# A change to a kernel

A Trainium2 kernel in raw Bass. Each change is traced through the code before it is run; then its result is given, and at the end why.

## The inputs

From the reference program:

~~~python
kernel_name = 'mk_decoder_postln_d2_seqx_r8_97b760'
~~~

The reference program's inputs, by name, type and shape:

~~~text
x: float32 [32, 128, 128]
ctx_512: float32 [32, 128, 64]
L0_attn_Wq: float32 [4096, 128]
L0_attn_bq: float32 [4096]
L0_attn_Wk: float32 [512, 128]
L0_attn_bk: float32 [512]
L0_attn_Wv: float32 [512, 128]
L0_attn_bv: float32 [512]
L0_attn_Wo: float32 [128, 4096]
L0_attn_bo: float32 [128]
L0_attn_sinks: float32 [64]
L0_xattn_ln1_g: float32 [128]
L0_xattn_ln1_b: float32 [128]
L0_xattn_ln2_g: float32 [128]
L0_xattn_ln2_b: float32 [128]
L0_xattn_a1_wq: float32 [16, 128, 32]
L0_xattn_a1_wk: float32 [16, 128, 32]
L0_xattn_a1_wv: float32 [16, 128, 32]
L0_xattn_a1_li1_w: float32 [512, 128]
L0_xattn_a1_li1_b: float32 [128]
L0_xattn_a1_lnx_g: float32 [128]
L0_xattn_a1_lnx_b: float32 [128]
L0_xattn_a1_lny_g: float32 [128]
L0_xattn_a1_lny_b: float32 [128]
L0_xattn_a1_ln3_g: float32 [128]
L0_xattn_a1_ln3_b: float32 [128]
L0_xattn_a1_li2_w: float32 [128, 512]
L0_xattn_a1_li2_b: float32 [512]
L0_xattn_a1_li3_w: float32 [512, 128]
L0_xattn_a1_li3_b: float32 [128]
L0_xattn_a2_wq: float32 [16, 128, 32]
L0_xattn_a2_wk: float32 [16, 64, 32]
L0_xattn_a2_wv: float32 [16, 64, 32]
L0_xattn_a2_li1_w: float32 [512, 128]
L0_xattn_a2_li1_b: float32 [128]
L0_xattn_a2_lnx_g: float32 [128]
L0_xattn_a2_lnx_b: float32 [128]
L0_xattn_a2_lny_g: float32 [64]
L0_xattn_a2_lny_b: float32 [64]
L0_xattn_a2_ln3_g: float32 [128]
L0_xattn_a2_ln3_b: float32 [128]
L0_xattn_a2_li2_w: float32 [128, 512]
L0_xattn_a2_li2_b: float32 [512]
L0_xattn_a2_li3_w: float32 [512, 128]
L0_xattn_a2_li3_b: float32 [128]
L0_ffn_gate_w: float32 [8, 128]
L0_ffn_w1: float32 [8, 512, 128]
L0_ffn_w2: float32 [8, 128, 512]
L0_ffn_w3: float32 [8, 512, 128]
L1_attn_in_proj_weight: float32 [384, 128]
L1_attn_in_proj_bias: float32 [384]
L1_attn_rel_k_table: float32 [33, 8]
L1_attn_rel_v_table: float32 [33, 8]
L1_attn_out_w: float32 [128, 128]
L1_attn_out_b: float32 [128]
L1_xattn_Wq: float32 [128, 128]
L1_xattn_bq: float32 [128]
L1_xattn_Wk: float32 [64, 128]
L1_xattn_bk: float32 [128]
L1_xattn_Wv: float32 [64, 128]
L1_xattn_bv: float32 [128]
L1_xattn_Wo: float32 [128, 128]
L1_xattn_bo: float32 [128]
L1_ffn_W1: float32 [128, 512]
L1_ffn_b1: float32 [512]
L1_ffn_quantum_phases: float32 [512]
L1_ffn_quantum_weights_real: float32 [512]
L1_ffn_quantum_weights_imag: float32 [512]
L1_ffn_W2: float32 [512, 128]
L1_ffn_b2: float32 [128]
~~~

## The kernel

This version passes the check below. Parts that the changes do not touch are left out, as marked.

~~~python
from contextlib import ExitStack
import concourse.bass as bass
from concourse import mybir
from concourse.alu_op_type import AluOpType as ALU
ACT = mybir.ActivationFunctionType
X_AXIS = mybir.AxisListType.X
F32 = mybir.dt.float32
BF16 = mybir.dt.bfloat16
NB = 32
S = 128
DM = 128
# ... lines 12 to 18 stand in the diff
        return
    eng.wait_ge(sem, value)
def count(b, per, add):
    return b * per + add
def back(b, n, per):
    return (b, n) if n >= 0 else (b - 1, n + per)
def early(b):
    return isinstance(b, int) and b < 2
def late(b):
    return isinstance(b, int) and b + 2 >= NB
# ... lines 29 to 32 left out
        for par in (0, 1):
# ... lines 34 to 40 left out
def spread(row, parts=128):
    n = row.shape[0]
    return row.rearrange("(a n) -> a n", a=1).broadcast_to([parts, n])
class Norm:
    def __init__(self, g, name, per, ctx):
# ... lines 46 to 69 left out
class Globals:
    def __init__(self, nc, t, ctx):
        self.nc, self.t, self.ctx, self.phase = nc, t, ctx, None
        sb = self.sb
        self.ident = sb("ident", [128, 128], F32)
# ... lines 75 to 89 left out
    def sb(self, name, shape, dt=F32, ctx=None):
        return (ctx or self.ctx).enter_context(self.nc.sbuf_tensor(name, shape, dt))
    def sem(self, name):
        sem = (self.phase or self.ctx).enter_context(self.nc.semaphore(name))
        if self.phase:
            self.phase_sems.append(sem)
        return sem
# ... lines 97 to 110 left out
    def banks(self, names, ctx):
        return [ctx.enter_context(self.nc.psum_tensor(n, [128, BANK], F32)) for n in names]
class Area:
    def __init__(self, tile):
        self.whole, self.used = tile, 0
    def take(self, width):
        first, self.used = self.used, self.used + width
        assert self.used <= self.whole.shape[1]
        return self.whole[:, first:self.used]
class Weights:
    def __init__(self, g, name, area):
        self.g, self.name, self.loads, self.tiles, self.area = g, name, [], {}, area
        self.loaded = g.sem(name + "weights_loaded")
    def tile(self, key, shape, src, where=None):
        tile = self.area.take(shape[1])
        self.tiles[key] = tile
        self.loads.append((tile if where is None else where(tile), src))
        return tile
# ... lines 129 to 136 left out
def declare_weights(g):
# ... lines 138 to 141 left out
    chunks = lambda tile: tile[:, :].rearrange("p (c n) -> p c n", n=DM)
    rows = lambda m: m.rearrange("(c p) n -> p c n", p=128)
# ... lines 144 to 147 left out
        w.tile("wv", [128, 512], t[src + "wv"], lambda x: x[0:dy, :])
        w.tile("wo", [128, 4 * DM], rows(t[src + "li1_w"]), chunks)
        w.tile("bo", [128, DM], spread(t[src + "li1_b"]), lambda x: x[:, :])
# ... lines 151 to 165 left out
def declare_later_weights(g):
    t = g.t
    area = Area(g.weights_area)
    chunks = lambda tile: tile[:, :].rearrange("p (c n) -> p c n", n=DM)
    rows = lambda m: m.rearrange("(c p) n -> p c n", p=128)
# ... lines 171 to 174 left out
    w.tile("b2", [128, DM], spread(t["L1_ffn_b2"]), lambda x: x[:, :])
# ... lines 176 to 179 left out
    for name, shape in (("wq", [128, 128]), ("wq_rep", [128, 512]), ("wk_rep", [128, 512]), ("wv", [128, 128]), ("wo", [128, 128]), ("keys", [128, 16 * 63]),
                        ("values", [128, 32 * 32]), ("bq", [128, 1]), ("bv", [128, 1]), ("bq_rep", [128, 4]), ("bk_rep", [128, 4]),
                        ("own_scaled", [128, 128]), ("own", [128, 128]), ("row_head", [128, 4]), ("row_position", [128, 4])):
        w.tile(name, shape, t["L1_attn_" + name], lambda x: x[:, :])
    w.tile("bo", [128, DM], spread(t["L1_attn_out_b"]), lambda x: x[:, :])
# ... lines 185 to 194 stand in the diff
    nc = g.nc
    steps = g.sem("setup_steps")
    ctx_loaded = g.sem("context_loaded")
    with nc.Block() as block:
# ... lines 199 to 203 left out
        def _(pool):
            pool.memset(g.eps[:, :], EPS).then_inc(steps, 1)
            pool.memset(g.minus_half[:, :], -0.5).then_inc(steps, 1)
            pool.memset(g.ident[:, :], 0.0).then_inc(steps, 1)
# ... lines 208 to 214 left out
def self_attention(g):
    nc, t = g.nc, g.t
    H, HK, HD, G4 = 64, 8, 64, 4
    NG = H // G4
    NP = NG // 2
    XL, XW = 2, NB // 2
    NCH = H * HD // 128
    SCALE = HD ** -0.5
    with ExitStack() as ctx:
        sb = lambda name, shape, dt=F32: g.sb("a_" + name, shape, dt, ctx)
        wq = sb("wq", [128, H * HD])
        wk2 = sb("wk2", [128, HK * 128])
        wv = sb("wv", [128, HK * HD])
        wo = sb("wo", [128, NCH * DM])
        bq = sb("bq", [128, NCH])
        bk2 = sb("bk2", [128, HK])
        bv = sb("bv", [128, HK * HD])
        bo = sb("bo", [128, DM])
# ... lines 233 to 237 left out
        kT = sb("kT", [128, 2, HK * S])
        v = sb("v", [128, 2, HK * HD])
        qT = sb("qT", [128, 2, 4 * S])
        ex, probs = sb("ex", [128, 2, G4 * S]), sb("probs", [128, 2, G4 * S])
        probsT = sb("probsT", [128, 4, G4 * S])
        oT = sb("oT", [128, 2, 4 * S])
        max_neg, shift = sb("max_neg", [128, 2, G4]), sb("shift", [128, 2, G4])
        sums, sink_arg, sink_exp = sb("sums", [128, 2, G4]), sb("sink_arg", [128, 2, G4]), sb("sink_exp", [128, 2, G4])
        denom, rden = sb("denom", [128, 2, G4]), sb("rden", [128, 2, G4])
# ... lines 247 to 250 left out
        p_s, p_t, p_o = [s_even, s_odd], [pt0, pt1], [po0, po1]
        norm = Norm(g, "a_ln", 4, ctx)
        sem = lambda n: g.sem("a_" + n)
# ... lines 254 to 259 left out
        scores_done, max_ready, shift_ready, ex_ready = sem("scores_done"), sem("max_ready"), sem("shift_ready"), sem("ex_ready")
        arg_ready, sinkexp_ready, denom_ready, rden_ready = sem("arg_ready"), sem("sinkexp_ready"), sem("denom_ready"), sem("rden_ready")
        probsT_done, probsT_ready = sem("probsT_done"), sem("probsT_ready")
        probs_ready = sem("probs_ready")
        oT_done, oT_ready = sem("oT_done"), sem("oT_ready")
        y_done, res_ready, res2_ready = sem("y_done"), sem("res_ready"), sem("res2_ready")
# ... lines 266 to 271 left out
        with nc.Block() as block:
            @block.sync
            def _(sp):
# ... lines 275 to 279 left out
                sp.dma_start(wv[:, :], t["L0_attn_WvT"]).then_inc(weights, 16)
                sp.dma_start(bv[:, :], spread(t["L0_attn_bv"])).then_inc(weights, 16)
                sp.dma_start(bq[:, :], t["L0_attn_bqT"]).then_inc(weights, 16)
                sp.dma_start(sinks[:, :], spread(t["L0_attn_sinks"])).then_inc(weights, 16)
                sp.dma_start(wq[:, :], t["L0_attn_WqT"]).then_inc(weights, 16)
                sp.dma_start(wo[:, :].rearrange("p (c n) -> p c n", n=DM), t["L0_attn_WoT"].rearrange("(c p) n -> p c n", p=128)).then_inc(w_wo, 16)
                sp.dma_start(bo[:, :], spread(t["L0_attn_bo"])).then_inc(w_wo, 16)
                sp.dma_start(ln_g[:, :], spread(t["L0_xattn_ln1_g"])).then_inc(w_wo, 16)
                sp.dma_start(ln_b[:, :], spread(t["L0_xattn_ln1_b"])).then_inc(w_wo, 16)
# ... lines 289 to 291 left out
            def _(pool):
# ... lines 293 to 295 left out
                pool.affine_select(out=m, in_=m, compare_op=ALU.is_ge, fill=NEG, base=0,
                                   pattern=[[0, G4], [-1, S]], channel_multiplier=1).then_inc(mask_ready, 1)
# ... lines 298 to 336 left out
                def divide(b, gr):
                    n = count(b, NG, gr)
                    par = gr % 2
                    pool.wait_ge(rden_ready, n + 1)
                    need(pool, probsT_done, n - 1)
                    pool.tensor_tensor(probs[:, par, :].rearrange("p (h k) -> p h k", k=S), ex[:, par, :].rearrange("p (h k) -> p h k", k=S),
                                       rden[:, par, :].rearrange("p (h a) -> p h a", a=1).broadcast_to([128, G4, S]), ALU.mult).then_inc(probs_ready, 1)
# ... lines 344 to 356 left out
            def _(act):
# ... lines 358 to 369 left out
                def exps(b, gr):
# ... lines 371 to 375 left out
                    for j in range(G4):
                        ins = act.activation(ex[:, par, j * S:(j + 1) * S], p_s[par][:, j * S:(j + 1) * S], ACT.Exp,
                                             bias=shift[:, par, j:j + 1], scale=SCALE, accum_out=sums[:, par, j:j + 1])
# ... lines 379 to 395 left out
            def _(dve):
# ... lines 397 to 416 left out
                def invert(b, gr):
                    n = count(b, NG, gr)
                    par = gr % 2
                    dve.wait_ge(denom_ready, n + 1)
                    need(dve, probs_ready, n - 1)
                    dve.reciprocal(rden[:, par, :], denom[:, par, :]).then_inc(rden_ready, 1)
                def probsT_copy(b, gr):
                    n = count(b, NG, gr)
                    dve.wait_ge(probsT_done, n + 1)
                    need(dve, oT_done, count(b, NP, gr // 2 - 1))
                    dve.tensor_copy(probsT[:, gr % 4, :], p_t[gr % 2][:, :]).then_inc(probsT_ready, 1)
                def oT_copy(b, k):
                    n = count(b, NP, k)
                    dve.wait_ge(oT_done, n + 1)
                    need(dve, y_done, n - 1)
                    dve.tensor_copy(oT[:, k % 2, :], p_o[k % 2][:, :]).then_inc(oT_ready, 1)
# ... lines 433 to 483 left out
            def _(pe):
# ... lines 485 to 487 left out
                def transpose_x(b, par):
                    pe.wait_ge(x_ready, b + 1)
                    need(pe, q_ready, count(b - 1, NP, 5) if not (isinstance(b, int) and b == 0) else 0)
                    pe.transpose(p_q[:, 0:S], x_in[:, par, :], g.ident[:, :]).then_inc(xT_done, 1)
# ... lines 492 to 519 left out
                def score(b, gr, par):
# ... lines 521 to 532 left out
                    ins.then_inc(scores_done, 1)
                def transpose_probs(b, gr):
                    n = count(b, NG, gr)
                    r = gr % 2
                    pe.wait_ge(probs_ready, n + 1)
                    need(pe, probsT_ready, n - 1)
                    for j in range(G4):
                        ins = pe.transpose(p_t[r][:, j * S:(j + 1) * S], probs[:, r, j * S:(j + 1) * S], g.ident[:, :])
                    ins.then_inc(probsT_done, 1)
                def weigh(b, k, par):
                    n = count(b, NP, k)
                    pe.wait_ge(probsT_ready, count(b, NG, 2 * k + 2))
                    need(pe, oT_ready, n - 1)
                    for r in (0, 1):
                        ins = pe.matmul(p_o[k % 2][r * HD:(r + 1) * HD, :], v[:, par, k * HD:(k + 1) * HD], probsT[:, (2 * k + r) % 4, :], start=True, stop=True)
                    ins.then_inc(oT_done, 1)
                def project_o(b, k):
# ... lines 550 to 552 left out
                    pe.wait_ge(oT_ready, n + 1)
# ... lines 554 to 556 left out
                    ins.then_inc(y_done, 1)
# ... lines 558 to 581 left out
                for gr in (NG - 2, NG - 1):
                    transpose_probs(NB - 1, gr)
                for k in (NP - 2, NP - 1):
# ... lines 585 to 596 stand in the diff
        W = g.weights[cfg.name]
        kvw = DY if not cfg.own_keys else DM
        x_in, y_in = sb("x_in", [128, DM]), sb("y_in", [128, DY])
# ... lines 600 to 612 stand in the diff
        sem = lambda n: g.sem(cfg.name + n)
# ... lines 614 to 627 stand in the diff
                if cfg.later_mask:
                    pool.memset(keep[:, :], 1.0).then_inc(keep_one, 1)
                    pool.wait_ge(keep_one, 1)
# ... lines 631 to 633 left out
                def copy_in(b):
                    g.wait_apart(pool, T_done, b)
                    ins = pool.tensor_copy(x_in[:, :], cols(q_src, b, DM))
                    if not cfg.own_keys:
# ... lines 638 to 664 stand in the diff
                act.wait_ge(W.loaded, W.total)
                def T_copy(b):
                    act.wait_ge(T_done, b + 1)
                    if cfg.affine:
                        act.activation(xT[:, :], p_a[:, 0:S], ACT.Identity, scale=W["gx"][:, 0:1], bias=W["bx"][:, 0:1])
                        src = p_a[0:kvw, 0:S] if cfg.own_keys else p_a[0:kvw, S:2 * S]
                        act.activation(yT[0:kvw, :], src, ACT.Identity, scale=W["gy"][0:kvw, 0:1], bias=W["by"][0:kvw, 0:1]).then_inc(T_ready, 1)
                    else:
                        act.activation(xT[:, :], p_a[:, 0:S], ACT.Copy)
                        act.activation(yT[0:kvw, :], p_a[0:kvw, S:2 * S], ACT.Copy).then_inc(T_ready, 1)
                def q_copy(b, par):
                    act.wait_ge(q_done, b + 1)
                    if cfg.bias:
                        for c in range(4):
                            ins = act.activation(qT[:, par, c * S:(c + 1) * S], p_b[:, c * S:(c + 1) * S], ACT.Identity, bias=W["bq"][:, c:c + 1])
                    else:
                        ins = act.activation(qT[:, par, :], p_b[:, :], ACT.Copy)
                    ins.then_inc(q_ready, 1)
# ... lines 683 to 718 stand in the diff
                        dve.tensor_copy(v[:, par, :], p_b[:, 0:16 * HD]).then_inc(v_ready, 1)
                def shifts(b, gr):
                    n = count(b, NG, gr)
                    par = gr % 2
# ... lines 723 to 789 stand in the diff
            @block.tensor
            def _(pe):
# ... lines 792 to 798 stand in the diff
                    else:
                        pe.wait_ge(x_ready, count(b, 2, 2))
                        pe.transpose(p_a[:, 0:S], x_in[:, :], g.ident[:, :])
                        pe.transpose(p_a[0:DC, S:2 * S], y_in[:, :], g.ident[:, :]).then_inc(T_done, 1)
                def project_q(b):
                    pe.wait_ge(T_ready, b + 1)
                    need(pe, res_ready, b - 2)
                    for c in range(4):
                        ins = pe.matmul(p_b[:, c * S:(c + 1) * S], W["wq"][:, c * 128:(c + 1) * 128], xT[:, :], start=True, stop=True)
                    ins.then_inc(q_done, 1)
                def project_k(b):
                    pe.wait_ge(T_ready, b + 1)
                    for c in range(4):
                        ins = pe.matmul(p_a[:, c * S:(c + 1) * S], W["wk"][0:kvw, c * 128:(c + 1) * 128], yT[0:kvw, :], start=True, stop=True)
                    ins.then_inc(k_done, 1)
                def project_v(b):
                    pe.wait_ge(q_ready, b + 1)
                    pe.matmul(p_b[:, 0:16 * HD], yT[0:kvw, :], W["wv"][0:kvw, :], start=True, stop=True).then_inc(v_done, 1)
                def score(b, gr, par):
                    n = count(b, NG, gr)
# ... lines 819 to 825 stand in the diff
                                        start=True, stop=True, tile_position=(r, 0))
                    ins.then_inc(scores_done, 1)
                def transpose_probs(b, gr):
                    n = count(b, NG, gr)
                    pe.wait_ge(probs_ready, n + 1)
                    need(pe, probsT_ready, n)
# ... lines 832 to 859 stand in the diff
                        pe.wait_ge(v_ready, NB)
                        need(pe, res_ready, b)
                    else:
                        pe.wait_ge(v_ready, b + 3)
                    for c in range(OC):
                        ins = pe.matmul(p_b[:, 0:DM], oT[:, c * S:(c + 1) * S], W["wo"][:, c * DM:(c + 1) * DM], start=(c == 0), stop=(c == OC - 1))
                    ins.then_inc(y_done, 1)
                def b_known_last(b):
                    return isinstance(b, int) and b + 3 > NB
                transpose_in(0)
                project_q(0)
                project_k(0)
                project_v(0)
# ... lines 873 to 902 stand in the diff
class NormBlock:
    def __init__(self, g, name, per, ctx):
        nc = g.nc
        self.g, self.per = g, per
        sb = lambda n, w: ctx.enter_context(nc.sbuf_tensor(name + n, [128, per, BB, w], F32))
        self.stats, self.mv, self.var_eps, self.rstd = sb("_stats", 6), sb("_mean_var", 2), sb("_var_eps", 1), sb("_rstd", 1)
        self.stats_done, self.moments = g.sem(name + "_stats_done"), g.sem(name + "_moments_ready")
        self.eps_added, self.rstd_ready = g.sem(name + "_eps_added"), g.sem(name + "_rstd_ready")
# ... lines 911 to 940 left out
def mlp(g, name):
# ... lines 942 to 944 left out
    W = g.weights[name]
# ... lines 946 to 948 left out
    with ExitStack() as ctx:
        sb = lambda n, shape, dt=F32: g.sb(name + n, shape, dt, ctx)
# ... lines 951 to 954 left out
        p_t, h0, h1, p_y = g.banks([name + n for n in ("pt", "h0", "h1", "py")], ctx)
        p_h = [h0, h1]
        norm = NormBlock(g, name + "ln", 2 if two_norms else 1, ctx)
        sem = lambda n: g.sem(name + n)
        x_ready, T_done, T_ready, h_done, h_ready, y_done = (sem(n) for n in ("x_ready", "T_done", "T_ready", "h_done", "h_ready", "y_done"))
# ... lines 960 to 969 left out
        with nc.Block() as block:
            @block.gpsimd
            def _(pool):
# ... lines 973 to 978 left out
                def finish(i):
# ... lines 980 to 991 left out
                    if two_norms:
                        pool.wait_ge(n1_ready, i + 1)
                        need(pool, xc_ready, i)
                        pool.tensor_tensor(four(n1g[:, :]), four(n1[:, :]), wide(W["ln_g"]), ALU.mult).then_inc(n1g_ready, 1)
# ... lines 996 to 1162 left out
                def transpose_in(i):
                    pe.wait_ge(x_ready, i + 1)
                    need(pe, T_ready, i)
                    for k in range(BB):
                        ins = pe.transpose(p_t[:, k * S:(k + 1) * S], x_in[:, k * DM:(k + 1) * DM], g.ident[:, :])
                    ins.then_inc(T_done, 1)
# ... lines 1169 to 1203 left out
NE = 8
# ... lines 1205 to 1227 left out
    W = g.weights["f_"]
    with ExitStack() as ctx:
        sb = lambda n, shape, dt=F32: g.sb("fg_" + n, shape, dt, ctx)
# ... lines 1231 to 1235 left out
        dist, far, keep, chosen, others, up, ex, masked = (sb(n, [128, 2, NB, NE]) for n in ("dist", "far", "keep", "chosen", "others", "up", "ex", "masked"))
        total, mult = sb("total", [128, 2, NB]), sb("mult", [128, 2, NB])
        parts = sb("parts", [128, 2, NB, NE])
        p_t, p_g = g.banks(["fg_pt", "fg_pg"], ctx)
        sem = lambda n: g.sem("fg_" + n)
        x_ready, T_done, T_ready, gate_done, scores_ready, expert_ready, top_done, place_done, step, ex_ready, weight_ready = (
            sem(n) for n in ("x_ready", "T_done", "T_ready", "gate_done", "scores_ready", "expert_ready", "top_done", "place_done", "step", "ex_ready", "weight_ready"))
# ... lines 1243 to 1324 left out
    W = g.weights["f_"]
    with ExitStack() as ctx:
        sb = lambda n, shape, dt=F32: g.sb("f_" + n, shape, dt, ctx)
# ... lines 1328 to 1335 left out
        p_a, p_b, p_y = [a0, a1], [b0, b1], [y0, y1]
        norm = NormBlock(g, "f_ln", 1, ctx)
        sem = lambda n: g.sem("f_" + n)
        a_done, b_done, silu_ready, h_ready, y_done, weighed_ready, acc_ready, total_ready, out_ready, acc_zero = (
            sem(n) for n in ("a_done", "b_done", "silu_ready", "h_ready", "y_done", "weighed_ready", "acc_ready", "total_ready", "out_ready", "acc_zero"))
# ... lines 1341 to 1375 left out
                def weigh(i, e):
                    n = count(i, NE, e)
                    if e == 0:
                        dve.wait_ge(w_ready, i + 1)
                    dve.wait_ge(y_done, count(i, NM, FC * (e + 1)))
                    need(dve, acc_ready, n - 1)
                    dve.tensor_tensor(weighed[:, e % 2, :].rearrange("p (k n) -> p k n", n=DM), p_y[e % 2][:, :].rearrange("p (k n) -> p k n", n=DM),
                                      w_now[:, 0, e:BB * NE:NE].rearrange("p (k a) -> p k a", a=1).broadcast_to([128, BB, DM]), ALU.mult).then_inc(weighed_ready, 1)
# ... lines 1384 to 1436 left out
RH, RD, RT = 16, 8, NB
# ... lines 1438 to 1446 left out
def distance_scores(g, xT_all, scores_dram):
    nc = g.nc
    W = g.weights["g_"]
    SCALE = RD ** -0.5
    with ExitStack() as ctx:
        sb = lambda n, shape, dt=F32: g.sb("g1_" + n, shape, dt, ctx)
# ... lines 1453 to 1455 left out
        sem = lambda n: g.sem("g1_" + n)
# ... lines 1457 to 1513 left out
def group_attention(g, xT_all, oT_all, scores_dram, probs_dram):
    nc = g.nc
    W = g.weights["g_"]
    with ExitStack() as ctx:
        sb = lambda n, shape, dt=F32: g.sb("g2_" + n, shape, dt, ctx)
# ... lines 1519 to 1523 left out
        scores, moved, ex, probs = (sb(n, [128, 2, BANK]) for n in ("scores", "moved", "ex", "probs"))
        top, total, inv = (sb(n, [128, 2, RH]) for n in ("top", "total", "inv"))
        probsT, o_all, o = sb("probsT", [128, 4 * S]), sb("o_all", [128, 4 * S]), sb("o", [128, 2, S])
        p_q, p_k, p_v, p_s, p_t, p_o, p_oT = g.banks(["g2_" + n for n in ("pq", "pk", "pv", "ps", "pt", "po", "poT")], ctx)
        sem = lambda n: g.sem("g2_" + n)
        xT_ready, xT_repeated, q_done, q_ready, k_done, k_masked, k_summed, k_ready, v_done, v_ready = (
            sem(n) for n in ("xT_ready", "xT_repeated", "q_done", "q_ready", "k_done", "k_masked", "k_summed", "k_ready", "v_done", "v_ready"))
        s_done, s_ready, top_ready, moved_ready, ex_ready, total_ready, inv_ready, probs_ready = (
            sem(n) for n in ("s_done", "s_ready", "top_ready", "moved_ready", "ex_ready", "total_ready", "inv_ready", "probs_ready"))
        t_done, t_ready, o_done, o_masked, o_ready, oT_done, oT_ready = (
            sem(n) for n in ("t_done", "t_ready", "o_done", "o_masked", "o_ready", "oT_done", "oT_ready"))
# ... lines 1535 to 1539 left out
        def rows(dram, j):
            part = dram[j * SG:(j + 1) * SG] if isinstance(j, int) else dram[bass.ds(j * SG, SG)]
            return part.rearrange("s t n -> (s t) n")
        with nc.Block() as block:
# ... lines 1544 to 1573 left out
                def divide(j, par, k):
                    pool.wait_ge(inv_ready, j + 1)
                    need(pool, t_done, j - 1)
                    need(pool, stored[par], k)
                    pool.tensor_tensor(heads(probs[:, par, :]), heads(ex[:, par, :]), per_head(inv[:, par, :]), ALU.mult).then_inc(probs_ready, 1)
# ... lines 1579 to 1596 left out
                def probsT_copy(j):
                    act.wait_ge(t_done, j + 1)
                    need(act, o_done, j)
                    act.activation(probsT[:, :], p_t[:, :], ACT.Copy).then_inc(t_ready, 1)
                def oT_copy(j):
                    act.wait_ge(oT_done, j + 1)
                    act.activation(of_group(oT_all, j), p_oT[:, 0:S].rearrange("p (s t) -> p s t", s=SG), ACT.Identity, bias=W["bv"][:, 0:1]).then_inc(oT_ready, 1)
# ... lines 1604 to 1682 left out
            def _(pe):
# ... lines 1684 to 1691 left out
                def project_v(j, par):
                    pe.wait_ge(xT_repeated, j + 1)
                    need(pe, v_ready, j)
                    for s in range(SG):
                        ins = pe.matmul(p_v[:, s * S:(s + 1) * S], xT_rep[:, par, s * S:(s + 1) * S], W["wv"][:, :], start=True, stop=True)
                    ins.then_inc(v_done, 1)
# ... lines 1698 to 1704 left out
                def transpose_probs(j, par):
                    pe.wait_ge(probs_ready, j + 1)
                    need(pe, t_ready, j)
                    for c in range(4):
                        ins = pe.transpose(p_t[:, c * S:(c + 1) * S], probs[:, par, c * S:(c + 1) * S], g.ident[:, :])
                    ins.then_inc(t_done, 1)
                def weigh(j, par):
# ... lines 1712 to 1718 left out
                def transpose_o(j, par):
                    pe.wait_ge(o_ready, j + 1)
                    need(pe, oT_ready, j)
                    pe.transpose(p_oT[:, 0:S], o[:, par, :], g.ident[:, :]).then_inc(oT_done, 1)
# ... lines 1723 to 1747 left out
def distance_values(g, oT_all, probs_dram):
    nc = g.nc
    W = g.weights["g_"]
    with ExitStack() as ctx:
        sb = lambda n, shape, dt=F32: g.sb("g3_" + n, shape, dt, ctx)
        probs, probsT = sb("probs", [128, 2, BANK]), sb("probsT", [128, 2, BANK])
        values, oT = sb("values", [128, 2, 4 * RD]), sb("oT", [128, 2, S])
        res, res2 = sb("res", [128, DM]), sb("res2", [128, DM])
        t0, t1, p_o, p_y = g.banks(["g3_" + n for n in ("t0", "t1", "po", "py")], ctx)
        p_t = [t0, t1]
        norm = Norm(g, "g3_ln", 1, ctx)
        sem = lambda n: g.sem("g3_" + n)
        loaded = [sem(f"loaded{k}") for k in (0, 1)]
        values_ready, t_done, t_ready, o_done, oT_ready, y_done, res_ready, res2_ready, out_ready = (
            sem(n) for n in ("values_ready", "t_done", "t_ready", "o_done", "oT_ready", "y_done", "res_ready", "res2_ready", "out_ready"))
        def place(dram, t):
            return dram[:, t, :] if isinstance(t, int) else dram[:, bass.ds(t, 1), :].rearrange("s a n -> s (a n)")
        with nc.Block() as block:
            @block.sync
            def _(sp):
                for t in (0, 1):
                    sp.dma_start(probs[:, t, :], place(probs_dram, t)).then_inc(loaded[t], 16)
                with sp.Fori(1, NB // 2) as i:
                    for par in (0, 1):
                        sp.wait_ge(t_done, i * 2 + par - 1)
                        sp.dma_start(probs[:, par, :], place(probs_dram, i * 2 + par)).then_inc(loaded[par], 16)
            @block.gpsimd
            def _(pool):
# ... lines 1776 to 1778 left out
                def finish(t):
                    pool.wait_ge(res_ready, t + 1)
                    need(pool, out_ready, t)
                    pool.tensor_tensor(res2[:, :], res[:, :], W["bo"][:, :], ALU.add).then_inc(res2_ready, 1)
# ... lines 1783 to 1794 left out
            def _(act):
                def body(t, par, first, last):
                    act.wait_ge(t_done, t + 1)
                    need(act, o_done, t - 1)
                    act.activation(probsT[:, par, :], p_t[par][:, :], ACT.Copy).then_inc(t_ready, 1)
                over_pairs(act, body)
            @block.vector
            def _(dve):
                def add_o(t, par):
                    dve.wait_ge(o_done, t + 1)
                    need(dve, y_done, t - 1)
                    dve.tensor_tensor(oT[:, par, :], p_o[:, 0:S], cols(oT_all, t, S), ALU.add).then_inc(oT_ready, 1)
                def add_x(t):
                    dve.wait_ge(y_done, t + 1)
# ... lines 1809 to 1827 left out
            def _(pe):
                def transpose(t, par, k):
                    pe.wait_ge(loaded[par], k + 16)
                    need(pe, t_ready, t - 1)
                    for c in range(4):
                        ins = pe.transpose(p_t[par][:, c * S:(c + 1) * S], probs[:, par, c * S:(c + 1) * S], g.ident[:, :])
                    ins.then_inc(t_done, 1)
                def weigh(t, par):
                    pe.wait_ge(t_ready, t + 1)
                    pe.wait_ge(values_ready, t + 1)
                    need(pe, oT_ready, t)
                    for c in range(4):
                        ins = pe.matmul(p_o[32 * c:32 * c + 32, 0:S], values[:, par, :], probsT[:, par, c * S:(c + 1) * S], start=True, stop=True)
                    ins.then_inc(o_done, 1)
                def project(t, par):
                    pe.wait_ge(oT_ready, t + 1)
                    need(pe, res_ready, t)
                    pe.matmul(p_y[:, 0:DM], oT[:, par, :], W["wo"][:, :], start=True, stop=True).then_inc(y_done, 1)
                def body(t, par, first, last):
                    transpose(t, par, stored_before(t, par))
                    if not first:
                        weigh(t - 1, 1 - par)
                    if not early(t):
                        project(t - 2, par)
                over_pairs(pe, body)
                weigh(NB - 1, 1)
# ... lines 1854 to 1864 stand in the diff
        declare_weights(g)
        setup(g)
# ... lines 1867 to 1881 left out
def lay_out(a):
# ... lines 1883 to 1889 left out
    bk = a["L0_attn_bk"].reshape(8, 64).T
# ... lines 1891 to 1912 left out
    def slots(w):
        out = np.zeros(w.shape[:-1] + (16, 32), w.dtype)
        out[..., :8] = w.reshape(w.shape[:-1] + (16, 8))
        return out.reshape(w.shape[:-1] + (512,))
    d = "L1_attn_"
    wq, wk, wv = (a[d + "in_proj_weight"][n * 128:(n + 1) * 128].T for n in range(3))
    bq, bk, bv = (a[d + "in_proj_bias"][n * 128:(n + 1) * 128] for n in range(3))
# ... lines 1920 to 1942 left out
    t[d + "row_position"] = t[d + "row_head"]
    for name in ("Wq", "Wk"):
# ... lines 1945 to 1952 stand in the diff
    import concourse.bacc as bacc
    from concourse.bass_utils import run_bass_kernel_spmd
# ... lines 1955 to 1960 left out
~~~

## The check

Each version is built for the chip and then run in the instruction-level simulator with its race detector on. The run must end, and the outputs must be finite and agree with the reference within bounds. A version can fail by a data race, a semaphore race, a deadlock, NaN or inf, wrong values, a read of memory that it has not written, or a refusal by the build. The simulator fills memory that was never written with NaN and refuses most reads of bytes that still belong to an earlier tile.

## Change 1, to the kernel above

~~~diff
--- before.py
+++ after.py
@@ -12,7 +12,7 @@
 DC = 64
 EPS = 1e-5
 BANK = 512
-WEIGHTS = 7200
+WEIGHTS = 7720
 NEG = -1e30
 def need(eng, sem, value):
     if isinstance(value, int) and value <= 0:
@@ -185,10 +185,10 @@
     w = g.weights["h_"] = Weights(g, "h_", area)
     w.tile("wq", [128, 512], t["L1_xattn_WqP"], lambda x: x[:, :])
     w.tile("wk", [128, 512], t["L1_xattn_WkP"], lambda x: x[0:DC, :])
-    w.tile("wv", [128, DM], t["L1_xattn_Wv"], lambda x: x[0:DC, :])
-    w.tile("wo", [128, DM], t["L1_xattn_Wo"], lambda x: x[:, :])
+    w.tile("wv", [128, 512], t["L1_xattn_WvP"], lambda x: x[0:DC, :])
+    w.tile("wo", [128, 4 * DM], rows(t["L1_xattn_WoP"]), chunks)
     w.tile("bo", [128, DM], spread(t["L1_xattn_bo"]), lambda x: x[:, :])
-    w.tile("bv", [128, DM], spread(t["L1_xattn_bv"]), lambda x: x[:, :])
+    w.tile("bv", [128, 512], spread(t["L1_xattn_bvP"]), lambda x: x[:, :])
     w.tile("bq", [128, 4], t["L1_xattn_bqP"], lambda x: x[:, :])
     w.tile("bk", [128, 4], t["L1_xattn_bkP"], lambda x: x[:, :])
 def setup(g):
@@ -585,12 +585,12 @@
                     weigh(NB - 1, k, 1)
                     project_o(NB - 1, k)
 class Heads16:
-    def __init__(self, name, hd, scale, width, own_keys, affine, bias, later_mask):
-        self.name, self.hd, self.scale, self.width = name, hd, scale, width
+    def __init__(self, name, scale, width, own_keys, affine, bias, later_mask):
+        self.name, self.scale, self.width = name, scale, width
         self.own_keys, self.affine, self.bias, self.later_mask = own_keys, affine, bias, later_mask
 def attention16(g, cfg):
     nc, t = g.nc, g.t
-    NG, G4, HD, DY = 4, 4, cfg.hd, cfg.width
+    NG, G4, HD, DY = 4, 4, 32, cfg.width
     OC = 16 * HD // 128
     with ExitStack() as ctx:
         sb = lambda name, shape, dt=F32: g.sb(cfg.name + name, shape, dt, ctx)
@@ -600,13 +600,13 @@
         xT, yT = sb("xT", [128, S]), sb("yT", [128, S])
         qT, kT = sb("qT", [128, 2, 4 * S]), sb("kT", [128, 2, 4 * S])
         v = sb("v", [128, 2, 16 * HD])
-        probs, probsT = sb("probs", [128, 2, G4 * S]), sb("probsT", [128, 2, G4 * S])
-        o, oT = sb("o", [128, 2, 16 * HD]), sb("oT", [128, OC * S])
+        ex, probs = sb("ex", [128, 2, G4 * S]), sb("probs", [128, 2, G4 * S])
+        probsT, oT = sb("probsT", [128, 2 * NG, G4 * S]), sb("oT", [128, OC * S])
         max_neg, shift = sb("max_neg", [128, 2, G4]), sb("shift", [128, 2, G4])
-        sums, rden = sb("sums", [128, 4, G4]), sb("rden", [128, 2, G4])
+        sums, rden = sb("sums", [128, 2, G4]), sb("rden", [128, 2, G4])
         res, res2 = sb("res", [128, DM]), sb("res2", [128, DM])
-        banks = g.banks([cfg.name + n for n in ("s0", "s1", "s2", "s3", "pt", "pv", "pa", "pb")], ctx)
-        p_s, (p_t, p_v, p_a, p_b) = banks[:4], banks[4:]
+        banks = g.banks([cfg.name + n for n in ("s0", "s1", "s2", "s3", "pt", "po", "pa", "pb")], ctx)
+        p_s, (p_t, p_o, p_a, p_b) = banks[:4], banks[4:]
         norm = Norm(g, cfg.name + "ln", 1, ctx)
         if cfg.later_mask:
             keep = sb("keep", [128, S])
@@ -614,14 +614,12 @@
         keep_one, keep_ready = sem("keep_one"), sem("keep_ready")
         x_ready, T_done, T_ready = sem("x_ready"), sem("T_done"), sem("T_ready")
         q_done, q_ready, k_done, k_ready, v_done, v_ready = (sem(n) for n in ("q_done", "q_ready", "k_done", "k_ready", "v_done", "v_ready"))
-        scores_done, max_ready, shift_ready, probs_ready = sem("scores_done"), sem("max_ready"), sem("shift_ready"), sem("probs_ready")
-        probsT_done, probsT_ready, pv_done, rden_ready, o_ready = sem("probsT_done"), sem("probsT_ready"), sem("pv_done"), sem("rden_ready"), sem("o_ready")
+        scores_done, max_ready, shift_ready, ex_ready = sem("scores_done"), sem("max_ready"), sem("shift_ready"), sem("ex_ready")
+        rden_ready, probs_ready, probsT_done, probsT_ready = sem("rden_ready"), sem("probs_ready"), sem("probsT_done"), sem("probsT_ready")
         oT_done, oT_ready, y_done, res_ready, res2_ready, out_ready = (sem(n) for n in ("oT_done", "oT_ready", "y_done", "res_ready", "res2_ready", "out_ready"))
         residual = g.x1 if cfg.name == "h_" else g.xc
         q_src = g.x1 if cfg.name == "h_" else g.nx
         k_src = g.context if cfg.name == "h_" else g.context_n
-        def group(tile, gr, width):
-            return tile.rearrange("p (c j d) -> p j c d", j=4, d=width)[:, gr]
         with nc.Block() as block:
             @block.gpsimd
             def _(pool):
@@ -638,27 +636,34 @@
                         ins.then_inc(x_ready, 1)
                         ins = pool.tensor_copy(y_in[:, :], cols(k_src, b, DC))
                     ins.then_inc(x_ready, 1)
+                def divide(b, gr):
+                    n = count(b, NG, gr)
+                    pool.wait_ge(rden_ready, n + 1)
+                    need(pool, probsT_done, n - 1)
+                    pool.tensor_tensor(probs[:, gr % 2, :].rearrange("p (h k) -> p h k", k=S), ex[:, gr % 2, :].rearrange("p (h k) -> p h k", k=S),
+                                       rden[:, gr % 2, :].rearrange("p (h a) -> p h a", a=1).broadcast_to([128, G4, S]), ALU.mult).then_inc(probs_ready, 1)
                 def finish(b, gr):
-                    if gr == 1:
+                    if gr == 0:
                         g.wait_apart(pool, res_ready, b + 1)
                         if cfg.name == "h_":
                             need(pool, out_ready, b)
                             pool.tensor_tensor(res2[:, :], res[:, :], W["bo"][:, :], ALU.add).then_inc(res2_ready, 1)
                         else:
                             pool.tensor_tensor(cols(g.xo, b, DM), res[:, :], W["bo"][:, :], ALU.add).then_inc(res2_ready, 1)
-                    if gr == 2:
+                    if gr == 1:
                         norm.pool_rstd(pool, b, 0)
                 copy_in(0)
                 copy_in(1)
                 def body(b, par, first, last):
                     for gr in range(NG):
-                        if gr in (1, 2) and not early(b):
+                        divide(b, gr)
+                        if gr in (0, 1) and not early(b):
                             finish(b - 2, gr)
                         if gr == 0 and not late(b):
                             copy_in(b + 2)
                 over_pairs(pool, body)
                 for b in (NB - 2, NB - 1):
-                    for gr in (1, 2):
+                    for gr in (0, 1):
                         finish(b, gr)
             @block.scalar
             def _(act):
@@ -683,36 +688,48 @@
                 def exps(b, gr):
                     n = count(b, NG, gr)
                     act.wait_ge(shift_ready, n + 1)
-                    need(act, probsT_done, n - 1)
-                    need(act, rden_ready, n - 3)
+                    need(act, probs_ready, n - 1)
                     for j in range(G4):
-                        ins = act.activation(probs[:, gr % 2, j * S:(j + 1) * S], p_s[gr][:, j * S:(j + 1) * S], ACT.Exp,
-                                             bias=shift[:, gr % 2, j:j + 1], scale=cfg.scale, accum_out=sums[:, gr, j:j + 1])
-                    ins.then_inc(probs_ready, 1)
+                        ins = act.activation(ex[:, gr % 2, j * S:(j + 1) * S], p_s[gr][:, j * S:(j + 1) * S], ACT.Exp,
+                                             bias=shift[:, gr % 2, j:j + 1], scale=cfg.scale, accum_out=sums[:, gr % 2, j:j + 1])
+                    ins.then_inc(ex_ready, 1)
+                def k_copy(b, par):
+                    act.wait_ge(k_done, b + 1)
+                    if cfg.bias:
+                        for c in range(4):
+                            ins = act.activation(kT[:, par, c * S:(c + 1) * S], p_a[:, c * S:(c + 1) * S], ACT.Identity, bias=W["bk"][:, c:c + 1])
+                    else:
+                        ins = act.activation(kT[:, par, :], p_a[:, :], ACT.Copy)
+                    ins.then_inc(k_ready, 1)
+                def oT_copy(b):
+                    act.wait_ge(oT_done, b + 1)
+                    need(act, y_done, b)
+                    act.activation(oT[:, :], p_o[:, :], ACT.Copy).then_inc(oT_ready, 1)
                 T_copy(0)
                 q_copy(0, 0)
+                k_copy(0, 0)
                 def body(b, par, first, last):
                     for gr in range(NG):
-                        exps(b, gr)
+                        if gr == 0 and not early(b):
+                            oT_copy(b - 2)
                         if gr == 0 and not last:
                             T_copy(b + 1)
+                        exps(b, gr)
                         if gr == 1 and not last:
                             q_copy(b + 1, 1 - par)
+                        if gr == 2 and not last:
+                            k_copy(b + 1, 1 - par)
                 over_pairs(act, body)
+                oT_copy(NB - 2)
+                oT_copy(NB - 1)
             @block.vector
             def _(dve):
                 dve.wait_ge(W.loaded, W.total)
                 if cfg.later_mask:
                     dve.wait_ge(keep_ready, 1)
-                def k_copy(b, par):
-                    dve.wait_ge(k_done, b + 1)
-                    if cfg.bias:
-                        dve.tensor_tensor(kT[:, par, :].rearrange("p (c s) -> p c s", s=S), p_a[:, :].rearrange("p (c s) -> p c s", s=S),
-                                          W["bk"][:, :].rearrange("p (c a) -> p c a", a=1).broadcast_to([128, 4, S]), ALU.add).then_inc(k_ready, 1)
-                    else:
-                        dve.tensor_copy(kT[:, par, :], p_a[:, :]).then_inc(k_ready, 1)
                 def v_copy(b, par):
                     dve.wait_ge(v_done, b + 1)
+                    need(dve, oT_done, b - 1)
                     if cfg.bias:
                         dve.tensor_tensor(v[:, par, :], p_b[:, 0:16 * HD], W["bv"][:, :], ALU.add).then_inc(v_ready, 1)
                     else:
@@ -723,67 +740,51 @@
                     dve.wait_ge(scores_done, n + 1)
                     dve.tensor_reduce(max_neg[:, par, :], p_s[gr][:, :].rearrange("p (h k) -> p h k", k=S), X_AXIS, ALU.max, negate=True).then_inc(max_ready, 1)
                     dve.wait_ge(max_ready, n + 1)
+                    need(dve, ex_ready, n - 1)
+                    dve.tensor_scalar(shift[:, par, :], max_neg[:, par, :], cfg.scale, None, ALU.mult).then_inc(shift_ready, 1)
+                def invert(b, gr):
+                    n = count(b, NG, gr)
+                    dve.wait_ge(ex_ready, n + 1)
                     need(dve, probs_ready, n - 1)
-                    dve.tensor_scalar(shift[:, par, :], max_neg[:, par, :], cfg.scale, None, ALU.mult).then_inc(shift_ready, 1)
-                def probsT_copy(b, gr):
-                    n = count(b, NG, gr)
-                    dve.wait_ge(probsT_done, n + 1)
-                    need(dve, pv_done, n - 1)
+                    dve.reciprocal(rden[:, gr % 2, :], sums[:, gr % 2, :]).then_inc(rden_ready, 1)
+                def probsT_copy(b, gr, par):
+                    dve.wait_ge(probsT_done, count(b, NG, gr + 1))
+                    need(dve, oT_done, b - 1)
+                    to = probsT[:, par * NG + gr, :]
                     if cfg.later_mask:
-                        dve.tensor_tensor(probsT[:, gr % 2, :].rearrange("p (h q) -> p h q", q=S), p_t[:, :].rearrange("p (h q) -> p h q", q=S),
+                        dve.tensor_tensor(to.rearrange("p (h q) -> p h q", q=S), p_t[:, :].rearrange("p (h q) -> p h q", q=S),
                                           keep[:, :].rearrange("p (a q) -> p a q", a=1).broadcast_to([128, G4, S]), ALU.mult).then_inc(probsT_ready, 1)
                     else:
-                        dve.tensor_copy(probsT[:, gr % 2, :], p_t[:, :]).then_inc(probsT_ready, 1)
-                def normalise(b, gr, par):
-                    n = count(b, NG, gr)
-                    dve.wait_ge(probs_ready, n + 1)
-                    dve.reciprocal(rden[:, gr % 2, :], sums[:, gr, :]).then_inc(rden_ready, 1)
-                    dve.wait_ge(rden_ready, n + 1)
-                    dve.wait_ge(pv_done, n + 1)
-                    if gr == 0:
-                        need(dve, oT_done, b - 1)
-                    dve.tensor_tensor(group(o[:, par, :], gr, HD), p_v[:, 0:G4 * HD].rearrange("p (h d) -> p h d", d=HD),
-                                      rden[:, gr % 2, :].rearrange("p (h a) -> p h a", a=1).broadcast_to([128, G4, HD]), ALU.mult).then_inc(o_ready, 1)
-                def oT_copy(b):
-                    dve.wait_ge(oT_done, b + 1)
-                    need(dve, y_done, b)
-                    dve.tensor_copy(oT[:, :], p_a[:, 0:OC * S]).then_inc(oT_ready, 1)
+                        dve.tensor_copy(to, p_t[:, :]).then_inc(probsT_ready, 1)
                 def finish(b, gr):
                     if gr == 0:
                         dve.wait_ge(y_done, b + 1)
                         need(dve, res2_ready, b)
                         dve.tensor_tensor(res[:, :], p_b[:, 0:DM], cols(residual, b, DM), ALU.add).then_inc(res_ready, 1)
-                    if gr == 2:
+                    if gr == 1:
                         src = res2[:, :] if cfg.name == "h_" else cols(g.xo, b, DM)
                         g.wait_apart(dve, res2_ready, b + 1)
                         norm.dve_moments(dve, b, 0, src)
                     if gr == 3:
                         src, dst = (res2[:, :], g.x1) if cfg.name == "h_" else (cols(g.xo, b, DM), g.nx)
                         norm.dve_scale(dve, b, 0, cols(dst, b, DM), src).then_inc(out_ready, 1)
-                k_copy(0, 0)
                 v_copy(0, 0)
                 def body(b, par, first, last):
                     for gr in range(NG):
+                        if not first or gr >= 1:
+                            invert(*back(b, gr - 1, NG))
                         shifts(b, gr)
-                        if not first or gr >= 1:
-                            probsT_copy(*back(b, gr - 1, NG))
                         if not first or gr >= 2:
-                            normalise(*back(b, gr - 2, NG), par if gr >= 2 else 1 - par)
+                            probsT_copy(*back(b, gr - 2, NG), par if gr >= 2 else 1 - par)
                         if not early(b):
                             finish(b - 2, gr)
-                        if gr == 2 and not last:
-                            k_copy(b + 1, 1 - par)
                         if gr == 3 and not last:
                             v_copy(b + 1, 1 - par)
-                        if gr == 3 and not first:
-                            oT_copy(b - 1)
                 over_pairs(dve, body)
-                probsT_copy(NB - 1, NG - 1)
-                normalise(NB - 1, NG - 2, 1)
-                normalise(NB - 1, NG - 1, 1)
+                invert(NB - 1, NG - 1)
+                for gr in (NG - 2, NG - 1):
+                    probsT_copy(NB - 1, gr, 1)
                 for b in (NB - 2, NB - 1):
-                    if b == NB - 1:
-                        oT_copy(b)
                     for gr in range(NG):
                         finish(b, gr)
                 dve.wait_ge(out_ready, NB)
@@ -792,7 +793,7 @@
                 pe.wait_ge(W.loaded, W.total)
                 pe.wait_ge(g.setup_done, 1)
                 def transpose_in(b):
-                    need(pe, oT_ready, b - 2)
+                    need(pe, k_ready, b)
                     if cfg.own_keys:
                         pe.wait_ge(x_ready, b + 1)
                         pe.transpose(p_a[:, 0:S], x_in[:, :], g.ident[:, :]).then_inc(T_done, 1)
@@ -819,7 +820,7 @@
                     if gr == 0:
                         pe.wait_ge(q_ready, b + 1)
                         pe.wait_ge(k_ready, b + 1)
-                    need(pe, probs_ready, n - 3)
+                    need(pe, ex_ready, n - 3)
                     for c in range(4):
                         r = 32 * gr
                         ins = pe.matmul(p_s[gr][:, c * S:(c + 1) * S], qT[r:r + 32, par, c * S:(c + 1) * S], kT[r:r + 32, par, c * S:(c + 1) * S],
@@ -832,28 +833,18 @@
                     for j in range(G4):
                         ins = pe.transpose(p_t[:, j * S:(j + 1) * S], probs[:, gr % 2, j * S:(j + 1) * S], g.ident[:, :])
                     ins.then_inc(probsT_done, 1)
-                def weigh(b, gr, par):
-                    n = count(b, NG, gr)
-                    if gr == 0:
+                def weigh(b, half, par):
+                    if half == 0:
                         pe.wait_ge(v_ready, b + 1)
-                    pe.wait_ge(probsT_ready, n + 1)
-                    need(pe, o_ready, n)
-                    for c in range(G4):
-                        h = 4 * c + gr
-                        ins = pe.matmul(p_v[:, c * HD:(c + 1) * HD], probsT[:, gr % 2, c * S:(c + 1) * S],
-                                        v[:, par, h * HD:(h + 1) * HD], start=True, stop=True)
-                    ins.then_inc(pv_done, 1)
-                def transpose_o(b, par):
-                    pe.wait_ge(o_ready, count(b, NG, NG))
-                    if isinstance(b, int) and b == NB - 1:
-                        pe.wait_ge(oT_ready, b)
-                    elif isinstance(b, int) and b == NB - 2:
-                        pe.wait_ge(k_ready, NB)
-                    else:
-                        pe.wait_ge(k_ready, b + 3)
-                    for c in range(OC):
-                        ins = pe.transpose(p_a[:, c * S:(c + 1) * S], o[:, par, c * 128:(c + 1) * 128], g.ident[:, :])
-                    ins.then_inc(oT_done, 1)
+                        pe.wait_ge(probsT_ready, count(b, NG, NG))
+                        need(pe, oT_ready, b)
+                    for c in (2 * half, 2 * half + 1):
+                        for j in range(G4):
+                            h = 4 * c + j
+                            ins = pe.matmul(p_o[j * HD:(j + 1) * HD, c * S:(c + 1) * S], v[:, par, h * HD:(h + 1) * HD],
+                                            probsT[:, par * NG + j, c * S:(c + 1) * S], start=True, stop=True)
+                    if half == 1:
+                        ins.then_inc(oT_done, 1)
                 def project_o(b):
                     pe.wait_ge(oT_ready, b + 1)
                     if b_known_last(b):
@@ -873,30 +864,26 @@
                 def body(b, par, first, last):
                     for gr in range(NG):
                         score(b, gr, par)
-                        if not first or gr >= 1:
-                            transpose_probs(*back(b, gr - 1, NG))
-                        if gr == 0:
-                            if not early(b):
-                                project_o(b - 2)
-                            if not last:
-                                transpose_in(b + 1)
+                        if gr == 0 and not last:
+                            transpose_in(b + 1)
+                        if not first or gr >= 2:
+                            transpose_probs(*back(b, gr - 2, NG))
+                        if gr == 0 and not early(b):
+                            project_o(b - 2)
                         if gr == 1 and not last:
                             project_q(b + 1)
                         if gr == 2 and not last:
                             project_k(b + 1)
-                        if not first or gr >= 2:
-                            weigh(*back(b, gr - 2, NG), par if gr >= 2 else 1 - par)
-                        if gr == 3:
-                            if not last:
-                                project_v(b + 1)
-                            if not first:
-                                transpose_o(b - 1, 1 - par)
+                        if gr >= 2 and not first:
+                            weigh(b - 1, gr - 2, 1 - par)
+                        if gr == 3 and not last:
+                            project_v(b + 1)
                 over_pairs(pe, body)
-                transpose_probs(NB - 1, NG - 1)
-                weigh(NB - 1, NG - 2, 1)
-                weigh(NB - 1, NG - 1, 1)
                 project_o(NB - 2)
-                transpose_o(NB - 1, 1)
+                for gr in (NG - 2, NG - 1):
+                    transpose_probs(NB - 1, gr)
+                for half in (0, 1):
+                    weigh(NB - 1, half, 1)
                 project_o(NB - 1)
 BB = 4
 NBK = NB // BB
@@ -1854,11 +1841,11 @@
                 project(NB - 2, 0)
                 project(NB - 1, 1)
 def cross_self(g):
-    attention16(g, Heads16("b_", 32, 32 ** -0.5, DM, own_keys=True, affine=True, bias=False, later_mask=True))
+    attention16(g, Heads16("b_", 32 ** -0.5, DM, own_keys=True, affine=True, bias=False, later_mask=True))
 def cross_context(g):
-    attention16(g, Heads16("d_", 32, 32 ** -0.5, DC, own_keys=False, affine=True, bias=False, later_mask=False))
+    attention16(g, Heads16("d_", 32 ** -0.5, DC, own_keys=False, affine=True, bias=False, later_mask=False))
 def context_attention(g):
-    attention16(g, Heads16("h_", 8, 8 ** -0.5, DC, own_keys=False, affine=False, bias=True, later_mask=False))
+    attention16(g, Heads16("h_", 8 ** -0.5, DC, own_keys=False, affine=False, bias=True, later_mask=False))
 def program(nc, t, out):
     with ExitStack() as ctx:
         g = Globals(nc, t, ctx)
@@ -1945,8 +1932,10 @@
         t[f"L1_xattn_{name}P"] = c(slots(a[f"L1_xattn_{name}"]))
     for name in ("bq", "bk"):
         t[f"L1_xattn_{name}P"] = c(slots(a[f"L1_xattn_{name}"]).reshape(4, 128).T)
-    for name in ("Wv", "Wo", "bv", "bo"):
-        t[f"L1_xattn_{name}"] = c(a[f"L1_xattn_{name}"])
+    for name in ("Wv", "bv"):
+        t[f"L1_xattn_{name}P"] = c(slots(a[f"L1_xattn_{name}"]))
+    t["L1_xattn_WoP"] = c(slots(a["L1_xattn_Wo"].T).T)
+    t["L1_xattn_bo"] = c(a["L1_xattn_bo"])
     return t
 def kernel(**inputs):
     import numpy as np
~~~

### Trace

1. The diff in order.
- `WEIGHTS` goes from 7200 to 7720 columns.
- The `h_` tiles `wv`, `wo` and `bv` widen to 512 columns.
- `Heads16` loses `hd`; `HD` is 32 and `OC` is 4.
- Buffers: `ex` is new, `probsT` has 8 slots, `o` is gone, `sums` has 2 slots. Bank `p_v` becomes `p_o`.
- Semaphores: `ex_ready` is new; `pv_done` and `o_ready` go.
- Pool gains `divide`, and `finish` moves one group earlier.
- ACT gains `k_copy` and `oT_copy`; `T_copy(b + 1)` moves ahead of `exps`.
- DVE loses `k_copy`, `normalise` and `oT_copy`, and gains `invert`.
- PE: `transpose_in` waits on `k_ready`, `weigh` is in halves, `transpose_o` goes, and `transpose_probs` lags two groups instead of one.
- The host adds padded `WvP`, `bvP` and `WoP`.

2. Weights. The `h_` set grows from 512+512+128·4+8 = 1544 to 512·4+512+128+8 = 2696 columns, which is 1152 more, against 520 more in `WEIGHTS`. The other takers of the area are partly left out, so `assert self.used <= self.whole.shape[1]` cannot be totalled. In bytes 520 columns are 2080 per partition. Nothing printed shows an overflow.

3. Head mapping. `score` in group gr, column c uses rows `32 * gr`, so it handles slot 4c+gr. `weigh` uses `h = 4 * c + j` with `probsT[:, par * NG + j, c * S...]`, the same slot, and writes rows j·32 of chunk c. Chunk c of `oT` therefore holds slots 4c..4c+3 in order, which matches `WoP` rows c·128 on. Padded slots are zero in `WvP` and `bvP`. The values agree.

4. Operands of `weigh`. Output partitions 0, 32, 64 and 96 are quadrant starts. Each matmul has `start=True` and nothing accumulates, so the clearing of bits per bank and quadrant that the Trainium skill's PSUM page describes loses nothing. `ACT` reading `p_o` and `p_a` is legal, and Pool's `divide` touches SBUF only.

5. Ring slots.
- `ex` and `sums`: `exps` n waits `probs_ready` n−1, so divide n−2 is over, and with it invert n−2.
- `rden`: invert n waits `probs_ready` n−1, so divide n−2 has read it.
- `probs`: divide n waits `probsT_done` n−1.
- `probsT`: the copy for b waits `oT_done` b−1, so block b−2, the same parity, has been weighed.
- `shift`: waits `ex_ready` n−1.
- `p_s[gr]`: `score` waits `ex_ready` n−3, which is exps n−4, the same bank.
All close.

6. Bank `p_a`. `transpose_in(b + 1)` waits `k_ready` b+1, hence `k_copy(b)` has read it. `project_k` waits `T_ready`, hence `T_copy` has read it. `xT` and `yT`: `T_copy(b+1)` waits for `T_done`, whose transpose is queued behind `project_v(b)`; matmuls start and complete in program order, so the readers are over.

7. Bank `p_b` in a middle trip, b = 10. `project_o(8)` at gr 0 waits `v_ready` 11, so `v_copy(10)` has read the bank. `project_q(11)` needs `res_ready` 9, so the DVE has read block 8's y. `project_v(11)` waits `q_ready` 12. Closed.

8. Bank `p_b` in the first trip. Is `v_copy(0)` over when `project_q(1)` writes? The prologue has `project_v(0)` write `p_b[:, 0:16 * HD]`, and DVE's `v_copy(0, 0)` reads it after `v_done` 1. PE then runs body 0: `score(0,0)` waits `q_ready` 1 and `k_ready` 1; `transpose_in(1)` waits `k_ready` 1 and `x_ready`; `transpose_probs` is skipped, because `not first or gr >= 2` is false at gr 0; `project_o` is skipped by `early(b)`. At gr 1: `score(0,1)` has `need(pe, ex_ready, 1 - 3)`, which returns at once; `transpose_probs` is skipped again; then `project_q(1)` waits `T_ready` 2 and `need(pe, res_ready, -1)`, which is nothing.

9. Does `T_ready` 2 carry the DVE's read? It comes from `T_copy(1)`. ACT's order is `T_copy(0)`, `q_copy(0, 0)`, `k_copy(0, 0)`, then in body 0 gr 0 `T_copy(1)` before `exps(0,0)`. `T_copy(1)` waits only `T_done` 2. `k_ready` 1 now comes from ACT, no longer from DVE. `x_ready` 2 comes from Pool's `copy_in(1)`, queued ahead of any `divide` and waiting on `T_done`. No step on this chain waits on a DVE increment of this phase. The first PE wait on `v_ready` is in `weigh(0, 0)`, in body 1.

10. What ordered it before? PE ran `transpose_probs(0,0)` at gr 1 ahead of `project_q(1)`, waiting `probs_ready` 1 from `exps(0,0)`, which waits `shift_ready` 1 from DVE's `shifts(0,0)`, behind `v_copy(0, 0)` on the DVE's FIFO. Additionally `T_copy(1)` stood behind `exps(0,0)`. Both links are gone: the transpose lags two groups and `T_copy` moved up. So the DVE read of all 512 columns of `p_b` and the PE write of the same bank by `project_q(1)` are unordered.

11. Second trip, `project_q(2)` against `v_copy(1)`: `transpose_probs(0,3)` stands before it and waits `probs_ready` 4, from divide(0,3), from `invert(0,3)`, which DVE issues in body 1 after `v_copy(1)`. Ordered. The hole is in the first trip alone, in each of the three phases.

12. Deadlock. `oT_copy(b-2)` at body b waits `weigh(b-2, 1)`, issued in body b−1 gr 3. `T_copy(b+1)` waits `transpose_in(b+1)`, issued after `score(b,0)`, which needs `ex_ready` only up to (b−1,1). `v_copy(b+1)` needs `oT_done` b, from `weigh(b-1,1)`, issued just before `project_v(b+1)`. At the tail, `project_o(NB-2)` needs `v_ready` 32 and `res_ready` 30, both reached. No cycle appears.

13. Weighing. The mapping, rings and progress hold, and the space total is open but has no visible excess. The lost order on `p_b` between `v_copy(0)` and `project_q(1)` needs no unlucky schedule for a race detector that follows semaphores; the Trainium skill also states that such same-bank accesses are not arbitrated by hardware. The forecast is a data race on that PSUM bank in the first block of the first `attention16` phase.

Verdict before the run: it fails with a data race (chance of passing: 6 in 100).

### Result

The version failed with a data race.

~~~text
PsumBankConflict: PSUM bank conflict (core 0): PE WRITE(b_pb) and the earlier DVE READ(b_pb) both use PSUM bank 7, partitions 0-31, and nothing orders them: the earlier instruction is DVE instruction #2818 and engine PE is only synchronized with DVE instructions through #2817.
Prior Instruction I-7094 : DVE TensorCopy wait:S[b_v_done]>=1 out=[dt.float32@b_v_set:[[1024, 128], [1, 512]]] in=[dt.float32@b_pb_set:[[512, 128], [1, 512]]]  update:S[b_v_ready]++1
Current Instruction I-7533 :  PE Matmult wait:S[b_T_ready]>=2 out=[dt.float32@b_pb_set:[[512, 128], [1, 128]]] in=[dt.float32@b_xT_set:[[128, 128], [1, 128]], dt.float32@weights_set:[[7720, 128], [1, 128]]] start_tensor_calc=True stop_tensor_calc=True tile_size=(128, 128) tile_position=(0, 0) 
~~~

## Trying a fix

Steps 8 to 10 found this fault. The PE write that waits for `b_T_ready` 2 is `project_q(1)`; DVE #2818, reading `b_pb` after `b_v_done` 1, is `v_copy(0, 0)`. PE is synchronized with DVE only through #2817, one instruction short.

~~~diff
--- before.py
+++ after.py
@@ -804,4 +804,5 @@
                 def project_q(b):
                     pe.wait_ge(T_ready, b + 1)
+                    need(pe, v_ready, b)
                     need(pe, res_ready, b - 2)
                     for c in range(4):
~~~

Block b's query projection now waits until `v_copy(b - 1)` has emptied `p_b`, in all three phases. That copy needs only `project_v(b - 1)` and `weigh(b - 3, 1)`, both earlier on PE, so no cycle forms; the next `v_ready` increment comes after the wait. The other `p_b` handovers hold. A later fault that the first stop hid, likely in `h_` or in left-out lines, is the remaining risk. Chance of passing: 88 in 100.

The patched version passed the check.

The run confirms that the `v_ready` wait closes the fault and that the check finds no second one behind it; the patched version was not run on a chip. The patch is a cure, and later trips already had this order, so it gives up only the first-trip overlap. The forecast's "needs only" is false: `v_copy(b - 1)` also stands behind earlier DVE work, such as `shifts(b - 2, 3)`. No other printed place needs mending.

## Why change 1 failed

Another engine's last read of a PSUM bank must be ordered before the next TensorE write to the same quadrants of that bank. The Trainium skill's PSUM page gives the ground: hardware does not arbitrate the two in one bank and quadrant. Before the change, two indirect links through `shifts(0,0)`, queued behind `v_copy(0, 0)`, protected the bank. A chip would be exposed to a collision or wrong `v` if the accesses overlap (not run).

The trace in hindsight. The forecast was right, and by the right cause; steps 8 to 10 decided it.

Step 12 has a false count: `score(b,0)` "needs `ex_ready` only up to (b−1,1)". With n = 4b, `need(pe, ex_ready, n - 3)` asks for 4b−3 increments, the last from `exps` index 4b−4, which is (b−1,0). The conclusion is untouched.

Step 2 left the weights total open because lines are left out. The patched version passed with the same sizes, which settles that doubt and the deadlock question for the check. Step 11's order for `project_q(2)` stands.

To carry over. When a software pipeline's lag changes, or a step moves within its engine's queue or to another engine, recheck every reused buffer and PSUM bank, the first and last trips included: a wait that ordered the reuse only indirectly may now come too late or be gone.
